# A change to a kernel

A Trainium2 kernel in raw Bass. Each change is traced through the code before it is run; then its result is given, and at the end why.

## The inputs

From the reference program:

~~~python
kernel_name = 'mk_seq_postln_d2_jaxref_r4_341c7e'
~~~

The reference program's inputs, by name, type and shape:

~~~text
L0_attn_x: float32 [4, 512, 512]
L0_attn_qk_w: float32 [512, 512]
L0_attn_vg_w: float32 [1024, 512]
L0_attn_o_w: float32 [512, 512]
L0_attn_a_w: float32 [16, 512]
L0_attn_b_w: float32 [16, 512]
L0_attn_b_bias: float32 [16]
L0_attn_beta_bias: float32 [16]
L0_attn_A_log: float32 [16]
L0_attn_dt_bias: float32 [16]
L0_attn_q_conv_w: float32 [256, 1, 4]
L0_attn_k_conv_w: float32 [256, 1, 4]
L0_attn_v_conv_w: float32 [512, 1, 4]
L0_ffn_gate_weight: float32 [8, 512]
L0_ffn_gate_up_weights: float32 [8, 704, 512]
L0_ffn_down_weights: float32 [8, 512, 352]
L0_ffn_shared_gate_up: float32 [1408, 512]
L0_ffn_shared_down: float32 [512, 704]
L1_attn_in_proj_w: float32 [2048, 512]
L1_attn_conv_w: float32 [1024, 4]
L1_attn_conv_b: float32 [1024]
L1_attn_x_proj_w: float32 [160, 1024]
L1_attn_dt_proj_w: float32 [1024, 128]
L1_attn_dt_proj_b: float32 [1024]
L1_attn_A_log: float32 [1024, 16]
L1_attn_D: float32 [1024]
L1_attn_out_proj_w: float32 [512, 1024]
L1_ffn_W_up: float32 [2048, 512]
L1_ffn_W_gate: float32 [2048, 512]
L1_ffn_W_down: float32 [512, 2048]
~~~

## The kernel

This version passes the check below. Parts that the changes do not touch are left out, as marked.

~~~python
from contextlib import ExitStack
import numpy as np
import concourse.bass as bass
from concourse import mybir
F32 = mybir.dt.float32
F32R = mybir.dt.float32r
U32 = mybir.dt.uint32
ALU = mybir.AluOpType
ACT = mybir.ActivationFunctionType
AX_X = mybir.AxisListType.X
ds = bass.ds
P = 128
B, T, D = 4, 512, 512
KT = D // P
NTOK = B * T
H, DK, DV = 16, 16, 32
CH = 16
NCH = T // CH
# ... lines 19 to 21 left out
NQKV = 8
NPROJ = 12
E, FE = 8, 352
# ... lines 25 to 32 left out
EPS_RMS = float(np.finfo(np.float32).eps)
# ... lines 34 to 42 left out
def build(nc, a, out):
    ctx = ExitStack()
    with ctx:
# ... lines 46 to 75 left out
        ar = sb("arena", [P, 47104])
        def view(at, size, pat=None, **kw):
            v = ar[:, at:at + size]
            return v.rearrange(pat, **kw) if pat else v
# ... lines 80 to 88 left out
        V = view(28672, 8192, "p (l c v) -> p l c v", l=TL, c=NCH)
        V16 = view(28672, 8192, "p (g n v) -> p g n v", g=HG, n=B * NCH)
# ... lines 91 to 99 left out
        PM = view(EX + 6144, 4096, "p (j l i) -> p j l i", j=CH, l=2 * TL)
        PT = view(12288, 4096, "p (j l i) -> p j l i", j=CH, l=2 * TL)
        ptmp = view(16384, 3600)
        KQX = view(EX, 4096, "p (s l w m) -> p s l w m", s=2, l=TL, w=2)
        KX, QX = KQX[:, :, :, 0], KQX[:, :, :, 1]
        TX = view(EX + 4096, 2048, "p (s l m) -> p s l m", s=2, l=TL)
        AX_ = view(EX + 6144, 2048, "p (s l m) -> p s l m", s=2, l=TL)
        KDX = view(EX + 8192, 2048, "p (s l m) -> p s l m", s=2, l=TL)
        tmpA = sb("tmpA", [P, 4, 512])
        dec = sb("dec", [P, 4, TL * NCH])
        bcol, nbg, gC, dcol = (dec[:, i].rearrange("p (l c) -> p l c", l=TL) for i in range(4))
        tA = tmpA[:].rearrange("p a t -> p (a t)")
        S = tA[:, 0:512].rearrange("p (s l v) -> p s l v", s=2, l=TL)
        R = tA[:, 512:1024].rearrange("p (s l v) -> p s l v", s=2, l=TL)
        Vn = tA[:, 1024:1536].rearrange("p (s l v) -> p s l v", s=2, l=TL)
        kst = tA[:, 1536:2048].rearrange("p (g w m) -> p g w m", g=HG, w=2)
        small = sb("small", [P, 64])
        cst = sb("cst", [P, a["cst"].shape[1]])
        c0 = [0]
        def const(n):
            c0[0] += n
            return cst[:, c0[0] - n:c0[0]]
# ... lines 122 to 128 stand in the diff
        dl16 = const(CH * CH).rearrange("p (j i) -> p j i", j=CH)
        iota8 = const(8)
        convw = const(NQKV * 4).rearrange("p (c j) -> p c j", c=NQKV)
        hp = const(4)
        wab = const(KT * 32).rearrange("p (k m) -> p k m", k=KT)
        gw = const(KT * E).rearrange("p (k e) -> p k e", k=KT)
        mamc = const(NDT * 6).rearrange("p (c j) -> p c j", c=NDT)
        mamd = const(NDT)
        malog = const(NDT * NS).rearrange("p (c n) -> p c n", c=NDT)
        epsc = sb("epsc", [P, 4])
        onesd = sb("onesd", [P, P])
        r_ix = sb("r_ix", [P, 4, 8], U32)
        dtb2 = sb("dtb2", [P, NDT])
        negA2 = sb("negA2", [P, NDT * NS])
        tsc = sb("tsc", [P, 24])
        negA = sb("negA", [H, 1])
        bb = sb("bb", [H, 1])
        psum = ctx.enter_context(nc.psum_tensor("psum", [P, 8, 512], F32))
        g_scr = scratch("g_scr", (B, P, 4 * T))
        v_tok = scratch("v_tok", (B, T, H * DV))
        o_fm = scratch("o_fm", (B, H * DV, T))
        m_scr = scratch("m_scr", (P, TL * T))
        t_scr = scratch("t_scr", (P, TL * T))
# ... lines 152 to 158 stand in the diff
        f_dh f_ds f_hh f_hl xh_ok xl_ok cl_ok tw_in th_ok tl_ok ab_ok sum_mm sc_ok tq_ok t_g t_u t_s
        t_up t_act t_dn ach2 dch2 dch3""".split()
        names += [f"f_gin{i}" for i in range(4)] + [f"f_din{i}" for i in range(4)] + ["cw_in0", "cw_in1"] + [f"bc_in{q}" for q in range(2)]
        names += [f"o_out{b}" for b in range(B)] + ["ol_in0", "ol_in1"]
        s = {n: sem(n) for n in names}
        lnsq = tmpA[:]
        lnstd = dec[:, 0:2].rearrange("p a t -> p (a t)")
        lnrs = dec[:, 2:4].rearrange("p a t -> p (a t)")
# ... lines 167 to 173 stand in the diff
        hs = view(32512, 1024, "p (s t) -> p s t", s=2)
        hu = view(33536, 1024, "p (s t) -> p s t", s=2)
        hc = view(34560, 1024, "p (s t) -> p s t", s=2)
        hm = view(35584, 1024, "p (s t) -> p s t", s=2)
        ha = view(36608, 1024, "p (s t) -> p s t", s=2)
        rt = view(37632, 256)
        r_e = rt[:, 0:32].rearrange("p (t e) -> p t e", t=4)
        r_top = rt[:, 32:64].rearrange("p (t e) -> p t e", t=4)
        r_ixf = rt[:, 64:96].rearrange("p (t e) -> p t e", t=4)
        r_m0 = rt[:, 96:128].rearrange("p (t e) -> p t e", t=4)
        r_m1 = rt[:, 128:160].rearrange("p (t e) -> p t e", t=4)
        r_sum = rt[:, 160:164]
        r_inv = rt[:, 164:168]
        r_lg = rt[:, 168:200].rearrange("p (t e) -> p t e", t=4)
        xpw = view(8192, NDT * (DTR + 2 * NS), "p (k m) -> p k m", k=NDT)
        dtw = view(9472, DI)
        cw = view(10496, 2048, "p (s w) -> p s w", s=2)
        xdt = view(12544, 512)
        bcs = view(13056, 512)
        xs = view(13568, 8192, "p (s c t) -> p s c t", s=2, c=NDT)
        dt = view(21760, 8192, "p (s c t) -> p s c t", s=2, c=NDT)
        du = view(29952, 4096, "p (c t) -> p c t", c=NDT)
        BC = view(34048, 4096, "p (r w n t) -> p r w n t", r=2, w=2, n=2)
        dB = view(38144, 4096, "p (s j t) -> p s j t", s=4, j=2)
        dA = view(42240, 2048, "p (s j t) -> p s j t", s=2, j=2)
        cacc = view(44288, 1024, "p (s t) -> p s t", s=2)
        spu = view(44288, 2048)
        spe = tmpA[:].rearrange("p c t -> p (c t)")
        tgu = [view(at, 4096, "p (c w m) -> p c w m", c=4, w=2) for at in GU_AT]
        tdn = [view(at, 4096, "p (c m) -> p c m", c=8) for at in DN_AT]
        tg = view(8192, 2048, "p (c m) -> p c m", c=4)
        ts = view(10240, 1024, "p (s t) -> p s t", s=2)
        tu = view(11264, 1024, "p (s t) -> p s t", s=2)
# ... lines 207 to 212 stand in the diff
            for b in range(B):
                u = b % 2
                if b >= 2:
                    sp.wait_ge(s["y_mm"], b - 1)
                sp.wait_ge(s[f"o_out{b}"], 16)
                sp.dma_start(ot[:, u], o_fm[b].rearrange("(k p) t -> p k t", p=P)).then_inc(s[f"ol_in{u}"], 16)
                sp.dma_start(gl[:, u].rearrange("p k t -> p (k t)"), g_scr[b]).then_inc(s[f"ol_in{u}"], 16)
                if b == 0:
                    sp.dma_start(wo, a["wo"]).then_inc(s["xl_in"], 16)
                    sp.dma_start(x, a["x"]).then_inc(s["xl_in"], 16)
            if STAGE == 1:
                sp.wait_ge(s["ln_done"], B)
                sp.dma_start(out, x).then_inc(s["out_done"], 16)
        def ln_act(act, q):
            square_act(act, q)
            root_act(act, q)
        def square_act(act, q):
            act.wait_ge(s["ln_c"], q + 1)
            nc.scalar.activation(lnsq, x[:, :, (q % B) * T:(q % B + 1) * T], ACT.Square).then_inc(s["ln_sq"], 1)
        def root_act(act, q):
            act.wait_ge(s["ln_var"], q + 1)
            nc.scalar.activation(lnstd, psum[:, 7], ACT.Sqrt, bias=epsc[:, 1:2]).then_inc(s["ln_std"], 1)
# ... lines 235 to 237 left out
        def center_dve(dve, q):
            v = nc.vector
            xb = x[:, :, (q % B) * T:(q % B + 1) * T]
            dve.wait_ge(s["ln_mean"], q + 1)
            v.tensor_tensor(xb, xb, psum[:, 7].unsqueeze(1).broadcast_to([P, KT, T]), ALU.subtract).then_inc(s["ln_c"], 1)
# ... lines 243 to 245 left out
        def root_inverse_dve(dve, q):
            dve.wait_ge(s["ln_std"], q + 1)
            nc.vector.reciprocal(lnrs, lnstd).then_inc(s["ln_c2"], 1)
        def apply_scale_dve(dve, q):
            xb = x[:, :, (q % B) * T:(q % B + 1) * T]
            dve.wait_ge(s["ln_c2"], q + 1)
            nc.vector.tensor_tensor(xb, xb, lnrs.unsqueeze(1).broadcast_to([P, KT, T]), ALU.mult).then_inc(s["ln_done"], 1)
# ... lines 253 to 255 left out
        def mean_pe(pe, q):
            mm = nc.tensor.matmul
            pe.wait_ge(s["x_ok"], q + 1)
            xb = x[:, :, (q % B) * T:(q % B + 1) * T]
            for k in range(KT):
                ins = mm(psum[:, 7], onesd[:], xb[:, k], start=(k == 0), stop=(k == KT - 1))
            ins.then_inc(s["ln_mean"], 1)
        def var_pe(pe, q):
            mm = nc.tensor.matmul
            pe.wait_ge(s["ln_sq"], q + 1)
            for k in range(KT):
                ins = mm(psum[:, 7], onesd[:], lnsq[:, k], start=(k == 0), stop=(k == KT - 1))
# ... lines 268 to 289 left out
        def scan_sync(sp):
            sp.wait_ge(s["y_mm"], 2 * B)
# ... lines 292 to 340 left out
        def moe_pool(pool):
# ... lines 342 to 345 left out
            with pool.Fori(0, B * NC0 // 2) as h:
                for u in range(2):
# ... lines 348 to 350 left out
                    nc.gpsimd.tensor_tensor(hm[:, u], hs[:, u], hu[:, u], ALU.mult).then_inc(s["f_m1"], 1)
# ... lines 352 to 354 left out
                    nc.gpsimd.tensor_tensor(ha[:, u], hm[:, u], hc[:, u], ALU.mult).then_inc(s["f_act"], 1)
        def scan_pool(pool):
            for b in range(B):
                for it in range(ITS):
# ... lines 359 to 362 left out
                    for q in range(4):
                        k, j = 4 * f + q, 4 * h + 2 * (q % 2)
                        pool.wait_ge(s["red_mm"], k + 1)
                        nc.gpsimd.tensor_tensor(dB[:, q], du[:, j:j + 2],
                                                BC[:, f % 2, 0, q // 2].unsqueeze(1).broadcast_to([P, 2, T]),
                                                ALU.mult).then_inc(s["db_ok"], 1)
        def ternary_pool(pool):
            pool.sem_inc(s["t_act"], 2)
            with pool.Fori(0, B * NC1 // 2) as h:
                for u in range(2):
# ... lines 373 to 376 left out
                    nc.gpsimd.tensor_tensor(ta[:, u], ts[:, u], tu[:, u], ALU.mult).then_inc(s["t_act"], 1)
# ... lines 378 to 385 left out
        def moe_act(act):
# ... lines 387 to 401 left out
            def round_x(b):
                if b >= 2:
                    act.wait_ge(s["y_mm"], B + b - 1)
# ... lines 405 to 420 left out
        def scan_act(act):
# ... lines 422 to 426 left out
            def first_tap(b, c):
# ... lines 428 to 432 left out
                nc.scalar.activation(cacc[:, c % 2], psum[:, 4 + c % 2], ACT.Identity, scale=mamc[:, c, 3:4],
                                     bias=mamc[:, c, 4:5]).then_inc(s["c_first"], 1)
# ... lines 435 to 447 left out
            def dt_in(b, c0):
                for c in (c0, c0 + 1):
                    act.wait_ge(s["dt_mm"], NDT * b + c + 1)
                    if b >= 2 and c == 0:
                        act.wait_ge(s["y_mm"], 2 * B + b - 1)
                    nc.scalar.activation(dt[:, b % 2, c], psum[:, 4 + c % 2], ACT.Identity, bias=dtb2[:, c:c + 1]).then_inc(s["dt_ok"], 1)
# ... lines 454 to 534 left out
        def ternary_act(act):
# ... lines 536 to 554 left out
            for b in range(B):
                act.wait_ge(s["y_mm"], 3 * B)
# ... lines 557 to 570 left out
        def route_dve(dve, b, ch):
# ... lines 572 to 579 left out
            io = iota8.unsqueeze(1).broadcast_to([P, 4, E])
# ... lines 581 to 585 left out
            ch.link(v.reciprocal(r_inv, r_sum))
            ch.link(v.tensor_tensor(r_m0, r_m0, r_e, ALU.mult))
            v.tensor_tensor(r_m1, r_m0, r_inv.unsqueeze(2).broadcast_to([P, 4, E]), ALU.mult).then_inc(s["rt_d"], 1)
# ... lines 589 to 594 left out
        def residual_only(dve, q):
            xb = x[:, :, (q % B) * T:(q % B + 1) * T]
            dve.wait_ge(s["y_mm"], q + 1)
            nc.vector.tensor_tensor(xb, xb, psum[:, 0:4], ALU.add).then_inc(s["x_ok"], 1)
# ... lines 599 to 645 left out
        def residual_dve(dve, q):
            xb = x[:, :, (q % B) * T:(q % B + 1) * T]
            dve.wait_ge(s["y_mm"], q + 1)
            nc.vector.tensor_tensor(xb, xb, psum[:, 0:4], ALU.add).then_inc(s["x_ok"], 1)
            dve.wait_ge(s["x_ok"], q + 1)
            ln_dve(dve, q)
        def scan_dve(dve):
# ... lines 653 to 656 left out
            def conv(b, c):
                dve.wait_ge(s["c_first"], NDT * b + c + 1)
                o, ps = cacc[:, c % 2], psum[:, 4 + c % 2]
                for j in (1, 2, 3):
                    ins = v.scalar_tensor_tensor(out=o[:, j:], in0=ps[:, 0:T - j], scalar=mamc[:, c, 3 - j:4 - j],
                                                 in1=o[:, j:], op0=ALU.mult, op1=ALU.add)
# ... lines 663 to 675 left out
            def times_dt(b, h):
                dve.wait_ge(s["sp_f"], 2 * b + h + 1)
                dve.wait_ge(s["c_sil"], NDT * b + 4 * h + 4)
                v.tensor_tensor(du[:, 4 * h:4 * h + 4], dt[:, b % 2, 4 * h:4 * h + 4], xs[:, b % 2, 4 * h:4 * h + 4],
                                ALU.mult).then_inc(s["du_ok"], 1)
            def scan(b, it, q):
# ... lines 682 to 684 left out
                for i in range(2):
                    v.tensor_tensor_scan(dB[:, q, i], dA[:, q % 2, i], dB[:, q, i], 0.0, ALU.mult, ALU.add).then_inc(s["sc"], 1)
                if k:
                    times_c(k - 1)
            def times_c(k):
# ... lines 690 to 693 left out
                v.tensor_tensor(dB[:, q], dB[:, q], BC[:, f % 2, 1, q // 2].unsqueeze(1).broadcast_to([P, 2, T]),
                                ALU.mult).then_inc(s["hc_ok"], 1)
            def gate(b, c):
                xc, yc = xs[:, b % 2, c], dt[:, b % 2, c]
                dve.wait_ge(s["ys_ok"], NDT * b + c + 1)
                v.scalar_tensor_tensor(out=yc, in0=xc, scalar=mamd[:, c:c + 1], in1=yc, op0=ALU.mult,
# ... lines 700 to 702 left out
                v.tensor_tensor(yc, yc, psum[:, 4 + c % 2], ALU.mult).then_inc(s["z_ok"], 1)
            def residual_tile(b, m):
# ... lines 705 to 707 left out
                else:
                    dve.wait_ge(s["y_mm"], 2 * B + b + 1)
                v.tensor_tensor(xb, xb, psum[:, OUT_BANK[m]], ALU.add).then_inc(s["res_ok" if m < 3 else "x_ok"], 1)
# ... lines 711 to 755 left out
        def ternary_dve(dve):
# ... lines 757 to 761 left out
            ch.link(v.tensor_scalar(mean, mean, D / (F1 * D), EPS_T, ALU.mult, ALU.add))
            ch.link(v.tensor_scalar(tsc[:, 15:18], mean, -1.0, None, ALU.mult))
            ch.link(v.tensor_scalar(tsc[:, 18:21], mean, 0.5, None, ALU.mult))
            ch.link(v.tensor_scalar(tsc[:, 21:24], mean, -0.5, None, ALU.mult))
# ... lines 766 to 787 left out
            def residual(b):
                q = 3 * B + b
                xb = x[:, :, b * T:(b + 1) * T]
                dve.wait_ge(s["y_mm"], q + 1)
                v.scalar_tensor_tensor(out=xb, in0=psum[:, 0:4], scalar=tsc[:, 17:18], in1=xb, op0=ALU.mult,
                                       op1=ALU.add).then_inc(s["x_ok"], 1)
# ... lines 794 to 808 left out
            dve.wait_ge(s["x_ok"], 4 * B)
# ... lines 810 to 824 left out
        def moe_pe(pe):
            mm = nc.tensor.matmul
            R = lambda v: v
            for b in range(B):
                def gate_up(n, u):
                    pe.wait_ge(s["f_gh"], n + 1)
                    for w, done, free in ((0, "f_g", "f_s"), (1, "f_u", "f_up")):
# ... lines 832 to 834 left out
                        for k in range(KT):
                            c = k * 256 + w * P
                            wh, wl = guh[:, u % 2, c:c + P], gul[:, u % 2, c:c + P]
                            mm(psum[:, 4 + w], wh, xh[:, b % 2, k], start=(k == 0), stop=False)
                            mm(psum[:, 4 + w], wh, xl[:, b % 2, k], start=False, stop=False)
                            ins = mm(psum[:, 4 + w], wl, xh[:, b % 2, k], start=False, stop=(k == KT - 1))
# ... lines 841 to 843 left out
                    mm(psum[:, 6], sel, cbh[0:E + 1, b], start=True, stop=False)
                    mm(psum[:, 6], sel, cbl[0:E + 1, b], start=False, stop=True).then_inc(s["f_c"], 1)
                def down(n, u, first=False, last=False):
                    pe.wait_ge(s["f_ds"], n + 5)
                    pe.wait_ge(s["f_hl"], n + 3)
                    for m in range(KT):
                        wh, wl = (v[:, u % 2, m * P:(m + 1) * P] for v in (dnh, dnl))
                        mm(psum[:, m], wh, hah[:, u % 2], start=first, stop=False)
                        mm(psum[:, m], wh, hal[:, u % 2], start=False, stop=False)
                        ins = mm(psum[:, m], wl, hah[:, u % 2], start=False, stop=last)
# ... lines 854 to 858 left out
                for i in range(PEEL):
                    n = NC0 * b + i
                    gate_up(n, i % 4)
                    if i == 1:
                        pe.wait_ge(s["x_ok"], B + b)
# ... lines 864 to 875 left out
                pe.drain().then_inc(s["y_mm"], 1)
            ln_pe(pe, 2 * B - 1)
        def scan_pe(pe):
            mm = nc.tensor.matmul
            pe.wait_ge(s["xw_in"], 32)
            def proj(kind, b, c, bank, done):
                n = slot_of(kind, b) + c // 2
                pe.wait_ge(s[f"cw_in{n % 2}"], 16 * (n // 2 + 1))
                for k in range(KT):
                    at = ((c % 2) * KT + k) * P
                    ins = mm(psum[:, bank], cw[:, n % 2, at:at + P], x[:, k, b * T:(b + 1) * T], start=(k == 0), stop=(k == KT - 1))
# ... lines 887 to 901 left out
            def bc_part(b, h):
                if h == 0:
# ... lines 904 to 906 left out
                    if b >= 3:
                        pe.wait_ge(s["x_ok"], 2 * B + b - 2)
                for k in range(4 * h, 4 * h + 4):
                    ins = mm(psum[0:2 * NS, 6], xpw[:, k, DTR:], xs[:, b % 2, k], start=(k == 0), stop=(k == NDT - 1))
                if h:
                    ins.then_inc(s["xp_mm"], 1)
            def xdt_part(b, h):
                if h == 0:
                    pe.wait_ge(s["xd_ok"], 2 * b + 1)
                for k in range(4 * h, 4 * h + 4):
                    ins = mm(psum[:, 6], xpw[:, k, 0:DTR], xs[:, b % 2, k], start=(k == 0), stop=(k == NDT - 1))
                if h:
                    ins.then_inc(s["xp_mm"], 1)
            def dt_tiles(b, c0):
# ... lines 921 to 924 left out
                for c in (c0, c0 + 1):
                    pe.wait_ge(s["dt_ok"], NDT * b + c + 1)
                    mm(psum[:, 4 + c % 2], dtw[:, c * P:(c + 1) * P], xdt, start=True, stop=True).then_inc(s["dt_mm"], 1)
            def sums(b, it, q):
# ... lines 929 to 933 left out
                for i in range(2):
                    ins = mm(psum[:, 2 * (q % 2) + i], ident, dB[:, q, i], start=(n == 0), stop=(n == NS - 1))
# ... lines 936 to 942 left out
            def output(b, m, h):
# ... lines 944 to 955 left out
                for k in range(4 * h, 4 * h + 4):
                    ins = mm(psum[:, OUT_BANK[m]], cw[:, n % 2, k * P:(k + 1) * P], dt[:, b % 2, k],
                             start=(k == 0), stop=(k == NDT - 1))
                if h:
                    ins.then_inc(s["cw_used"], 1)
                    pe.drain().then_inc(s["out_mm" if m < 3 else "y_mm"], 1)
# ... lines 962 to 1002 left out
        def ternary_pe(pe):
            mm = nc.tensor.matmul
            pe.wait_ge(s["x_ok"], 3 * B)
            pe.wait_ge(s["ab_ok"], 12)
            mm(psum[:, 7, 0:12], onesd[:], tsc[:, 0:12], start=True, stop=True).then_inc(s["sum_mm"], 1)
# ... lines 1008 to 1010 left out
            for b in range(B):
                pe.wait_ge(s["xl_ok"], B + b + 1)
                def down(c):
# ... lines 1014 to 1016 left out
                    for m in range(KT):
                        w = qdn[c // 8][:, c % 8, m * P:(m + 1) * P]
                        mm(psum[:, m], w, tah[c % 4], start=(c == 0), stop=False)
                        ins = mm(psum[:, m], w, tal[c % 4], start=False, stop=(c == NC1 - 1))
                    ins.then_inc(s["t_dn"], 1)
                for c in range(NC1):
# ... lines 1023 to 1025 left out
                    for w, done, free in ((0, "t_g", "t_s"), (1, "t_u", "t_up")):
                        pe.wait_ge(s[free], n + 1)
                        for k in range(KT):
                            wt = qgu[c // 4][:, c % 4, w, k * P:(k + 1) * P]
                            mm(psum[:, 4 + w], wt, txh[:, k], start=(k == 0), stop=False)
                            ins = mm(psum[:, 4 + w], wt, txl[:, k], start=False, stop=(k == KT - 1))
                        ins.then_inc(s[done], 1)
                    if c == 2:
                        pe.wait_ge(s["x_ok"], 3 * B + b)
# ... lines 1035 to 1042 left out
                pe.drain().then_inc(s["y_mm"], 1)
            ln_pe(pe, 4 * B - 1)
        @block.sync
        def _(sp):
# ... lines 1047 to 1057 left out
            for hg in range(HG):
                for h in range(8):
                    c = (hg * 8 + h) * DV
                    sp.dma_start(V16[16 * h:16 * h + 16, hg],
                                 v_tok[:, :, c:c + DV].rearrange("b (n j) v -> j (b n) v", j=CH)
# ... lines 1063 to 1078 left out
            sp.dma_start(MT.rearrange("p l t -> p (l t)"), t_scr).then_inc(s["t_in"], 16)
            sp.wait_ge(s["o_ok"], 2 + NCH)
# ... lines 1081 to 1085 left out
            if STAGE >= 4:
                ternary_sync(sp)
            sp.wait_ge(s["out_done"], 64 if STAGE == 4 else 16)
        @block.gpsimd
        def _(pool):
            ch = Chain(pool, s["pch"])
            nc.gpsimd.memset(epsc[:, 0:1], EPS_L2).then_inc(s["ini"], 1)
            nc.gpsimd.memset(epsc[:, 1:2], EPS_LN).then_inc(s["ini"], 1)
            nc.gpsimd.memset(epsc[:, 2:3], EPS_RMS).then_inc(s["ini"], 1)
            nc.gpsimd.memset(onesd[:], 1.0 / D).then_inc(s["ini"], 1)
            pool.wait_ge(s["consts"], 16)
            pool.wait_ge(s["bc_used"], 4 + 4 * B)
            pool.wait_ge(s["qs_ok"], NQKV * B)
            pool.wait_ge(s["g_out"], 16 * B)
            pool.wait_ge(s["vt_out"], 16 * B)
            def expand(dst, src, i, done):
                nc.gpsimd.tensor_tensor(dst.rearrange("p l (h j) -> p l h j", h=8),
                                        src[:, :, ds(i * CH, CH)].unsqueeze(2).broadcast_to([P, TL, 8, CH]),
                                        bmask.unsqueeze(1).unsqueeze(3).broadcast_to([P, TL, 8, CH]),
                                        ALU.mult).then_inc(done, 1)
            with pool.Fori(0, NCH // 2) as half:
                for u in range(2):
# ... lines 1108 to 1114 stand in the diff
                    pool.wait_ge(s["kt_mm"], c + u + 1)
                    expand(KX[:, u], KQ[:, 0], c + u, s["kx2_ok"])
                    expand(QX[:, u], QT, c + u, s["qx_ok"])
            for b in range(B):
                u = b % 2
                pool.wait_ge(s[f"ol_in{u}"], 32 * (b // 2 + 1))
                nc.gpsimd.tensor_tensor(gl[:, u], gl[:, u], ot[:, u], ALU.mult).then_inc(s["og_ok"], 1)
            if STAGE >= 2:
                moe_pool(pool)
            if STAGE >= 3:
                scan_pool(pool)
            if STAGE >= 4:
                ternary_pool(pool)
        @block.scalar
        def _(act):
            ch = Chain(act, s["ach"])
            act.wait_ge(s["ini"], 4)
            act.sem_inc(s["o_ok"], 2)
            act.wait_ge(s["consts"], 16)
            act.sem_inc(s["g_free"], 2)
            ch.link(nc.scalar.activation(small[0:H, 0:1], hp[0:H, 3:4], ACT.Exp))
            ch.link(nc.scalar.mul(negA[:], small[0:H, 0:1], -1.0))
            ch.link(nc.scalar.activation(bb[:], hp[0:H, 1:2], ACT.Identity, bias=hp[0:H, 2:3]))
            rw = rows[0:H]
            gt = [gst[0:H, i] for i in range(4)]
            for b in range(B):
                for c in range(NQKV + 1):
                    if c < NQKV:
# ... lines 1143 to 1145 left out
                        nc.scalar.activation(acc[:, c % 2], psum[:, 6 + c % 2], ACT.Identity,
                                             scale=convw[:, c, 3:4]).then_inc(s["first_ok"], 1)
                    if c == 2:
# ... lines 1149 to 1152 left out
                        ch.link(nc.scalar.activation(rw[:, 1], psum[0:H, 3], ACT.Sigmoid, bias=bb[:]))
                        ch.link(nc.scalar.activation(gt[0], psum[0:H, 2], ACT.Identity, bias=hp[0:H, 0:1]))
# ... lines 1155 to 1171 left out
                    if c == 6:
                        act.wait_ge(s["nrm_mm"], b + 1)
                        if b:
                            act.wait_ge(s["ab_used"], 2 + 2 * b)
                        nc.scalar.activation(tmpA[0:64, 3], psum[0:64, 0], ACT.Sqrt, bias=epsc[0:64, 0:1]).then_inc(s["std_ok"], 1)
                for i in range(4):
                    act.wait_ge(s["g_mm"], 8 * b + i + 1)
                    nc.scalar.activation(gst[:, i], psum[:, 4 + i % 2], ACT.Silu).then_inc(s["g_free"], 1)
                if b:
                    act.wait_ge(s["vt_out"], 16 * b)
                for i in range(4):
                    act.wait_ge(s["g_mm"], 8 * b + 4 + i + 1)
                    nc.scalar.copy(vtok[:, :, i * P:(i + 1) * P],
                                   psum[:, 4 + i % 2].rearrange("p (t c) -> p t c", t=4)).then_inc(s["g_free"], 1)
            with act.Fori(0, NCH // 2) as half:
                for u in range(2):
                    c = 2 * half
                    act.wait_ge(s["ks_mm"], c + u + 1)
                    act.wait_ge(s["o_ok"], c + u + 2)
                    nc.scalar.copy(kst, psum[:, 2 * u:2 * u + 2, 0:2 * P].rearrange("p g (w m) -> p g w m", w=2)).then_inc(s["kst_ok"], 1)
                    act.wait_ge(s["tr_mm"], c + u + 1)
                    nc.scalar.copy(Vn[:, u], psum[:, 6, 256:512].rearrange("p (l v) -> p l v", l=TL)).then_inc(s["vn_ok"], 1)
# ... lines 1194 to 1207 stand in the diff
                if b + 1 < B:
                    o_square(b + 1)
                    o_root(b + 1)
                if b:
                    route_exp(act, b - 1)
                square_act(act, b)
                if b:
                    route_out(act, b - 1)
                root_act(act, b)
            route_exp(act, B - 1)
            route_out(act, B - 1)
            if STAGE >= 2:
                moe_act(act)
            if STAGE >= 3:
                scan_act(act)
            if STAGE >= 4:
                ternary_act(act)
        @block.vector
        def _(dve):
            ch = Chain(dve, s["dch"])
            v = nc.vector
            gt = [gst[0:H, i] for i in range(4)]
# ... lines 1230 to 1239 left out
            for b in range(B):
                for c in range(NQKV):
# ... lines 1242 to 1244 left out
                    for j in (1, 2, 3):
                        ins = v.scalar_tensor_tensor(out=o[:, j:], in0=ps[:, 0:T - j], scalar=convw[:, c, 3 - j:4 - j],
                                                     in1=o[:, j:], op0=ALU.mult, op1=ALU.add)
# ... lines 1248 to 1255 left out
                    if c == 2:
# ... lines 1257 to 1260 left out
                        ch.link(v.tensor_scalar(rows[0:H, 1], rows[0:H, 1], 2.0, None, ALU.mult))
                    if c == 5:
                        dve.wait_ge(s["std_ok"], b + 1)
                        v.reciprocal(tmpA[0:64, 2], tmpA[0:64, 3]).then_inc(s["rinv_ok"], 1)
                for i in range(4):
                    dve.wait_ge(s["bc_mm"], 4 * b + i + 1)
                    dst = KQ[:, 1 - i // 2, (i % 2) * B + b]
                    v.scalar_tensor_tensor(out=dst, in0=qks[:, i], scalar=SCALE if i < 2 else 1.0,
                                           in1=psum[:, (i + 1) % 2], op0=ALU.mult, op1=ALU.mult).then_inc(s["bc_used"], 1)
                dve.wait_ge(s["bc_used"], 4 + 4 * (b + 1))
                for hg in range(HG):
# ... lines 1272 to 1275 left out
                    ch.link(v.tensor_tensor(a0, pa, smask, ALU.mult))
                    ch.link(v.tensor_tensor(a1, pa, a0, ALU.subtract))
                    ch.link(v.tensor_tensor_scan(LT[:, l], a0, delta, 0.0, ALU.mult, ALU.add))
                    ch.link(v.tensor_tensor_scan(gm, a0, a1, 0.0, ALU.mult, ALU.add))
                    ch.link(v.tensor_tensor(QT[:, l], KQ[:, 1, l], gm, ALU.mult))
                    ch.link(v.tensor_tensor(t3, gm, delta, ALU.mult))
                    c3 = "p (c i) -> p c i"
                    ch.link(v.tensor_reduce(nbg[:, l], t3.rearrange(c3, i=CH), AX_X, ALU.add))
                    ch.link(v.tensor_tensor(t3, pb, delta, ALU.mult))
                    ch.link(v.tensor_reduce(bcol[:, l], t3.rearrange(c3, i=CH), AX_X, ALU.add))
                    ch.link(v.scalar_tensor_tensor(out=nbg[:, l], in0=nbg[:, l], scalar=-1.0, in1=bcol[:, l],
                                                   op0=ALU.mult, op1=ALU.mult))
                    ch.link(v.tensor_tensor(LTB[:, l], LT[:, l], delta, ALU.subtract))
                    ch.link(v.tensor_copy(gC[:, l], gm.rearrange(c3, i=CH)[:, :, CH - 1]))
                    ch.link(v.tensor_copy(dcol[:, l], LT[:, l].rearrange(c3, i=CH)[:, :, CH - 1]))
                    v.tensor_tensor(LTB[:, l], LTB[:, l], pb, ALU.mult).then_inc(s["ab_used"], 1)
            dve.wait_ge(s["ab_used"], 2 + 2 * B)
            with dve.Fori(0, NCH // 2) as half:
                for u in range(2):
                    c = 2 * half
                    dve.wait_ge(s["g1_mm"], 2 + c + u + 1)
                    g = psum[:, u, 0:256].rearrange("p (l i) -> p l i", l=TL)
                    v.tensor_tensor(MT[:, :, ds((c + u) * CH, CH)], g[:, :, 0:CH], LTB[:, :, ds((c + u) * CH, CH)], ALU.mult)
                    v.tensor_tensor(AT[:, :, ds((c + u) * CH, CH)], g[:, :, CH:2 * CH], LT[:, :, ds((c + u) * CH, CH)],
                                    ALU.mult).then_inc(s["g_ev"], 1)
            dve.wait_ge(s["v_in"], 256)
            ch.link(v.tensor_tensor(V, V, bcol.unsqueeze(3).broadcast_to([P, TL, NCH, DV]), ALU.mult))
            dve.wait_ge(s["g_out"], 16 * B)
            dve.wait_ge(s["vt_out"], 16 * B)
            ch.link(v.tensor_copy(PT, dl16.unsqueeze(2).broadcast_to([P, CH, 2 * TL, CH])))
            dve.wait_ge(s["m_in"], 256)
            for i in range(1, CH):
                t = ptmp[:, 0:2 * TL * i * i].rearrange("p (l j m) -> p l j m", l=2 * TL, j=i)
                ch.link(v.tensor_tensor(t, PT[:, 0:i, :, 0:i].rearrange("p j l m -> p l j m"),
                                        PM[:, 0:i, :, i].rearrange("p m l -> p l m").unsqueeze(2).broadcast_to([P, 2 * TL, i, i]),
                                        ALU.mult))
                ch.link(v.tensor_reduce(PT[:, 0:i, :, i].rearrange("p j l -> p l j"), t, AX_X, ALU.add, negate=True))
            dve.sem_inc(s["pt_ok"], 1)
            dve.wait_ge(s["t_in"], 16)
            def expand(dst, src, i, done):
                v.tensor_tensor(dst.rearrange("p l (h j) -> p l h j", h=8),
                                src[:, :, ds(i * CH, CH)].unsqueeze(2).broadcast_to([P, TL, 8, CH]),
                                bmask.unsqueeze(1).unsqueeze(3).broadcast_to([P, TL, 8, CH]), ALU.mult).then_inc(done, 1)
            v.memset(S[:, 0], 0.0).then_inc(s["s_ok"], 1)
            with dve.Fori(0, NCH // 2) as half:
                for u in range(2):
                    c = 2 * half
                    i = c + u
                    dve.wait_ge(s["o_mm"], i + 1)
                    expand(TX[:, u], MT, i, s["tx_ok"])
                    expand(AX_[:, u], AT, i, s["ax_ok"])
                    dve.wait_ge(s["kst_mm"], i + 1)
                    p1 = psum[:, 6, 0:256].rearrange("p (l v) -> p l v", l=TL)
                    v.tensor_tensor(R[:, u], p1, nbg[:, :, ds(i, 1)].broadcast_to([P, TL, DV]), ALU.mult).then_inc(s["dvx"], 1)
                    dve.wait_ge(s["dvx"], 2 * i + 1)
                    v.tensor_tensor(R[:, u], R[:, u], V[:, :, ds(i, 1), :].rearrange("p l o v -> p l (o v)"), ALU.add).then_inc(s["r_ok"], 1)
                    dve.wait_ge(s["kt_mm"], 2 + i + 1)
                    v.tensor_tensor(KDX[:, u], psum[:, 4:6].rearrange("p s (l m) -> p (s l) m", m=P),
                                    dcol[:, :, ds(i, 1)].broadcast_to([P, TL, P]), ALU.mult).then_inc(s["kdx_ok"], 1)
                    dve.wait_ge(s["s_ok"], i + 1)
                    v.tensor_tensor(S[:, 1 - u], S[:, u], gC[:, :, ds(i, 1)].broadcast_to([P, TL, DV]), ALU.mult).then_inc(s["dvx"], 1)
                    dve.wait_ge(s["dvx"], 2 * i + 2)
                    dve.wait_ge(s["st_mm"], i + 1)
                    v.tensor_tensor(S[:, 1 - u], S[:, 1 - u], psum[:, 7, 0:256].rearrange("p (l v) -> p l v", l=TL),
                                    ALU.add).then_inc(s["s_ok"], 1)
                    dve.wait_ge(s["o_mm"], 2 + i + 1)
                    v.tensor_tensor(O[:, :, :, ds(i * CH, CH)], kst[:, :, 1].rearrange("p g (h i) -> p g h i", h=8),
# ... lines 1343 to 1353 stand in the diff
                    gated(b + 1)
                if b == 0:
                    dve.wait_ge(s["xl_in"], 32)
                residual_only(dve, b)
                if b:
                    route_dve(dve, b - 1, ch)
                center_dve(dve, b)
                if b:
                    route_rest(dve, b - 1)
                scale_dve(dve, b)
            route_dve(dve, B - 1, ch)
            route_rest(dve, B - 1)
            if STAGE >= 2:
                moe_dve(dve)
            if STAGE >= 3:
                scan_dve(dve)
            if STAGE >= 4:
                ternary_dve(dve)
        @block.tensor
        def _(pe):
            mm = nc.tensor.matmul
            pe.wait_ge(s["consts"], 16)
            pe.wait_ge(s["wload"], 48)
            pe.sem_inc(s["g1_mm"], 2)
            pe.sem_inc(s["o_mm"], 2)
# ... lines 1379 to 1385 left out
            for b in range(B):
                pe.wait_ge(s["xload"], 64)
                xb = xin[:, :, b * T:(b + 1) * T]
                def proj(c, bank, done):
                    for k in range(KT):
                        ins = mm(psum[:, bank], wproj[:, c, k], xb[:, k], start=(k == 0), stop=(k == KT - 1))
                    ins.then_inc(done, 1)
                def spread(hg):
# ... lines 1394 to 1397 left out
                    mm(psum[:, 2], selkT[0:H, hg], rows[0:H, 0], start=True, stop=True)
                    mm(psum[:, 3], selkT[0:H, hg], rows[0:H, 1], start=True, stop=True).then_inc(s["ab_mm"], 1)
                for c in range(NQKV):
                    pe.wait_ge(s["conv_ok"], NQKV * b + c + 1)
                    proj(c, 6 + c % 2, s["conv_mm"])
                    if c == 1:
                        pe.wait_ge(s["ab_used"], 2 + 2 * b)
                        for w in range(2):
                            for k in range(KT):
                                ins = mm(psum[0:H, 2 + w], wab[:, k, w * H:(w + 1) * H], xb[:, k], start=(k == 0), stop=(k == KT - 1))
                        ins.then_inc(s["gt_mm"], 1)
                    if c == 5:
                        pe.wait_ge(s["sq_ok"], b + 1)
                        pe.wait_ge(s["bc_used"], 4 + 4 * b)
                        for i in range(4):
                            ins = mm(psum[32 * (i // 2):32 * (i // 2) + 32, 0], selk[:, i % 2], sq[:, i], start=(i % 2 == 0), stop=(i % 2 == 1))
                        ins.then_inc(s["nrm_mm"], 1)
                pe.wait_ge(s["rinv_ok"], b + 1)
                for i in range(4):
# ... lines 1417 to 1419 left out
                    mm(psum[:, (i + 1) % 2], selkT[r:r + 32, i % 2], tmpA[r:r + 32, 2], start=True, stop=True).then_inc(s["bc_mm"], 1)
# ... lines 1421 to 1432 left out
            with pe.Fori(0, NCH // 2) as half:
                for u in range(2):
# ... lines 1435 to 1437 left out
                    for l in range(TL):
                        ins = mm(psum[:, u, l * 32:(l + 1) * 32], KX[:, u, l], KQ[:, :, l, ds((c + u) * CH, CH)], start=True, stop=True)
                    ins.then_inc(s["g1_mm"], 1)
            with pe.Fori(0, NCH // 2) as half:
                for u in range(2):
# ... lines 1443 to 1446 left out
                    pe.wait_ge(s["o_ok"], i + 1)
                    pe.wait_ge(s["s_ok"], i + 1)
                    for l in range(TL):
                        q = DV * (l % B)
                        ins = mm(psum[q:q + DV, 2 * u + l // B, 0:2 * P], S[:, u, l], KQX[:, u, l].rearrange("p w m -> p (w m)"),
# ... lines 1452 to 1459 left out
                    pe.wait_ge(s["kst_ok"], i + 1)
                    pe.wait_ge(s["o_ok"], i + 2)
                    for g in range(HG):
                        ins = nc.tensor.transpose(psum[:, 6, g * P:(g + 1) * P], kst[:, g, 0], ident)
                    ins.then_inc(s["kst_mm"], 1)
                    keys_t(range(4, TL)).then_inc(s["kt_mm"], 1)
                    pe.wait_ge(s["r_ok"], i + 1)
                    pe.wait_ge(s["tx_ok"], i + 1)
                    for l in range(TL):
                        ins = mm(psum[:, 6, 256 + l * DV:256 + (l + 1) * DV], TX[:, u, l], R[:, u, l], start=True, stop=True)
                    ins.then_inc(s["tr_mm"], 1)
                    pe.wait_ge(s["vn_ok"], i + 1)
                    pe.wait_ge(s["kdx_ok"], 1 + i + 1)
                    for l in range(TL):
                        ins = mm(psum[:, 7, l * DV:(l + 1) * DV], KDX[:, u, l], Vn[:, u, l], start=True, stop=True)
                    ins.then_inc(s["st_mm"], 1)
                    pe.wait_ge(s["ax_ok"], i + 1)
                    for l in range(TL):
                        q = DV * (l % B)
                        ins = mm(psum[q:q + DV, 6, l // B * P:(l // B + 1) * P], Vn[:, u, l], AX_[:, u, l], start=True, stop=True)
                    ins.then_inc(s["o_mm"], 1)
            def mean_squares(b):
# ... lines 1482 to 1492 stand in the diff
                pe.wait_ge(s["on2"], 4 * (b + 1))
                pe.wait_ge(s["xl_in"], 32)
                if b:
                    pe.wait_ge(s["x_ok"], b)
                for m in range(KT):
# ... lines 1498 to 1503 stand in the diff
                if b:
                    weights_pe(pe, b - 1)
                var_pe(pe, b)
            logits_pe(pe, B - 1)
            weights_pe(pe, B - 1)
            if STAGE >= 2:
                moe_pe(pe)
            if STAGE >= 3:
                scan_pe(pe)
            if STAGE >= 4:
                ternary_pe(pe)
def kernel(**inp):
    import concourse.bacc as bacc
    from concourse.bass_utils import run_bass_kernel_spmd as run
    g = {k: np.asarray(v) for k, v in inp.items()}
    f = np.float32
    def tiles(w):
        r, c = w.shape
        return np.ascontiguousarray(w.reshape(r // P, P, c // P, P).transpose(3, 0, 2, 1))
    def lhs(w):
        return np.ascontiguousarray(w.T.reshape(w.shape[1] // P, P, w.shape[0]).transpose(1, 0, 2))
    def flat(v):
        return v.reshape(P, -1)
    p = np.arange(P)
    tok = np.arange(T)
    selk = np.zeros((P, 2, 32), f)
    selkT = np.zeros((P, 2, P), f)
    for c in range(2):
        for h in range(8):
            selk[16 * h:16 * h + 16, c, 8 * c + h] = 1
# ... lines 1534 to 1540 stand in the diff
    iota8 = np.broadcast_to(np.arange(E, dtype=f), (P, E))
    conv = np.concatenate([g["L0_attn_q_conv_w"], g["L0_attn_k_conv_w"], g["L0_attn_v_conv_w"]])[:, 0]
    convw = conv.reshape(NQKV, P, 4).transpose(1, 0, 2)
    hp = np.zeros((P, 4), f)
    for i, n in enumerate(("L0_attn_dt_bias", "L0_attn_b_bias", "L0_attn_beta_bias", "L0_attn_A_log")):
        hp[:H, i] = g[n]
    mamc = np.concatenate([g["L1_attn_conv_w"], g["L1_attn_conv_b"][:, None], g["L1_attn_dt_proj_b"][:, None]],
                          axis=1).reshape(NDT, P, 6).transpose(1, 0, 2)
# ... lines 1549 to 1558 stand in the diff
    }
    gu_w = g["L0_ffn_gate_up_weights"]
    sh = g["L0_ffn_shared_gate_up"]
    fs = sh.shape[0] // 2
    rows_all = NC0 * P
    gate = np.zeros((rows_all, D), f)
    up = np.zeros((rows_all, D), f)
    down = np.zeros((rows_all, D), f)
    gate[:E * FE] = gu_w[:, :FE].reshape(E * FE, D)
    up[:E * FE] = gu_w[:, FE:].reshape(E * FE, D)
    down[:E * FE] = g["L0_ffn_down_weights"].transpose(0, 2, 1).reshape(E * FE, D)
    gate[E * FE:E * FE + fs] = sh[:fs]
    up[E * FE:E * FE + fs] = sh[fs:]
    down[E * FE:E * FE + fs] = g["L0_ffn_shared_down"].T
    def gate_up(gt, upw, n):
        t = np.stack([gt.reshape(n, P, KT, P), upw.reshape(n, P, KT, P)])
        return t.transpose(1, 4, 3, 0, 2)
    gu0 = np.zeros((NC0, P, GUW), f)
    gu0[:, :, :2 * D] = gate_up(gate, up, NC0).reshape(NC0, P, 2 * D)
    own = np.minimum(np.arange(rows_all) // FE, E).reshape(NC0, P)
    for e in range(E + 1):
        gu0[:, e, 2 * D:] = own == e
    wu, wg, wd = g["L1_ffn_W_up"], g["L1_ffn_W_gate"], g["L1_ffn_W_down"]
    gu1 = np.stack([wu.reshape(NC1, P, KT, P), wg.reshape(NC1, P, KT, P)]).transpose(4, 1, 0, 3, 2).reshape(P, -1)
    dn1 = np.ascontiguousarray(wd.T).reshape(NC1, P, D).transpose(1, 0, 2).reshape(P, -1)
    arrays.update({
        "gu0": gu0,
        "dn0": down.reshape(NC0, P, D),
        "inw": tiles(g["L1_attn_in_proj_w"]).reshape(P, 8, 1024),
        "outw": lhs(g["L1_attn_out_proj_w"]).reshape(P, NDT, KT, P).transpose(0, 2, 1, 3).reshape(P, KT, 1024),
        "xpw": lhs(g["L1_attn_x_proj_w"]),
        "dtw": lhs(g["L1_attn_dt_proj_w"]).reshape(P, DI),
# ... lines 1591 to 1594 left out
    arrays = {n: np.ascontiguousarray(v) for n, v in arrays.items()}
    aps = {n: nc.dram_tensor(f"in_{n}", v.shape, mybir.dt.from_np(v.dtype), kind="ExternalInput").ap()
# ... lines 1597 to 1601 left out
    return np.ascontiguousarray(y.transpose(2, 1, 0)).reshape(B, T, D)
~~~

## The check

Each version is built for the chip and then run in the instruction-level simulator with its race detector on. The run must end, and the outputs must be finite and agree with the reference within bounds. A version can fail by a data race, a semaphore race, a deadlock, NaN or inf, wrong values, a read of memory that it has not written, or a refusal by the build. The simulator fills memory that was never written with NaN and refuses most reads of bytes that still belong to an earlier tile.

## Change 1, to the kernel above

~~~diff
--- before.py
+++ after.py
@@ -122,7 +122,7 @@
         ident = const(P)
         selk = const(2 * 32).rearrange("p (c h) -> p c h", c=2)
         selkT = const(2 * P).rearrange("p (c m) -> p c m", c=2)
-        bones = const(P)
+        headsum = const(KT * H).rearrange("p (k h) -> p k h", k=KT)
         delta = const(T)
         smask = const(T)
         bmask = const(8)
@@ -152,7 +152,7 @@
         names = """consts xload wload conv_mm first_ok conv_ok qs_ok g_mm g_free g_out vt_out ab_mm gt_mm gt_a gt_d
         gt_row sq_ok nrm_mm std_ok rinv_ok bc_mm bc_used ab_used dch ach pch ini kx_ok g1_mm g_ev m_out
         m_in t_out t_in v_in pt_ok kx2_ok qx_ok tx_ok ax_ok kt_mm kdx_ok ks_mm r_ok tr_mm vn_ok st_mm
-        s_ok o_mm o_ok osq_ok ostd_ok og_ok ms_mm kst_ok kst_mm xl_in on2 orv y_mm x_ok ln_mean ln_c
+        s_ok o_mm o_ok osq_ok ostd_ok og_ok ms_mm kst_ok kst_mm xl_in on2 orv hr_in obc_mm y_mm x_ok ln_mean ln_c
         ln_c2 ln_sq ln_var ln_std ln_done out_done dvx lg_mm rt_d rt_a rt_mm cb_ok ci f_du f_g f_u f_c
         f_s f_up f_cb f_m1 f_act xw_in cw_used c_mm c_first c_ok c_sil xp_mm xd_ok bc_out dt_mm dt_ok
         sp_a sp_d sp_f du_ok out_mm res_ok da_ok db_ok sc hc_ok red_mm ys_ok y_ok z_mm z_ok f_gh f_gs
@@ -167,7 +167,8 @@
         ot = view(37888, 4096, "p (s k t) -> p s k t", s=2, k=KT)
         gl = view(41984, 4096, "p (s k t) -> p s k t", s=2, k=KT)
         osq = view(34560, 2048, "p (k t) -> p k t", k=KT)
-        ostd = view(20480, 2048, "p (k t) -> p k t", k=KT)
+        ostd = view(20480, T)
+        headrow = view(20480 + T, KT * P, "p (k m) -> p k m", k=KT)
         wo = view(23808, 2048, "p (k m) -> p k m", k=KT)
         gu = view(25856, 4 * GUW, "p (s w) -> p s w", s=4)
         dn = view(30464, 4 * D, "p (s w) -> p s w", s=4)
@@ -207,6 +208,7 @@
         ta = view(12288, 1024, "p (s t) -> p s t", s=2)
         bc_scr = scratch("bc_scr", (B, 2 * NS, T))
         def attn_post_sync(sp):
+            sp.dma_start(headrow[0:H].rearrange("p k m -> p (k m)"), a["headrow"]).then_inc(s["hr_in"], 16)
             for b in range(B):
                 sp.dma_start(o_fm[b].rearrange("(g v) t -> v g t", v=DV),
                              O[DV * b:DV * b + DV].rearrange("p g h t -> p (g h) t")).then_inc(s[f"o_out{b}"], 16)
@@ -1108,7 +1110,7 @@
                     c = 2 * half
                     pool.wait_ge(s["g1_mm"], c + u + 1)
                     expand(KX[:, u], KQ[:, 0], c + u, s["kx_ok"])
-            pool.wait_ge(s["t_in"], 16)
+            pool.wait_ge(s["g1_mm"], 2 + NCH)
             with pool.Fori(0, NCH // 2) as half:
                 for u in range(2):
                     c = 2 * half
@@ -1194,14 +1196,13 @@
             def o_square(b):
                 act.wait_ge(s[f"ol_in{b % 2}"], 32 * (b // 2 + 1))
                 if b:
-                    act.wait_ge(s["ms_mm"], 4 * b)
+                    act.wait_ge(s["ms_mm"], b)
                 nc.scalar.activation(osq, ot[:, b % 2], ACT.Square).then_inc(s["osq_ok"], 1)
             def o_root(b):
                 if b:
-                    act.wait_ge(s["on2"], 4 * b)
-                for j in range(4):
-                    act.wait_ge(s["ms_mm"], 4 * b + j + 1)
-                    nc.scalar.activation(ostd[:, j], psum[:, 4 + j % 2], ACT.Sqrt, bias=epsc[:, 2:3]).then_inc(s["ostd_ok"], 1)
+                    act.wait_ge(s["on2"], KT * b)
+                act.wait_ge(s["ms_mm"], b + 1)
+                nc.scalar.activation(ostd[0:H], psum[0:H, 4], ACT.Sqrt, bias=epsc[0:H, 2:3]).then_inc(s["ostd_ok"], 1)
             o_square(0)
             o_root(0)
             for b in range(B):
@@ -1343,11 +1344,11 @@
                                     psum[:, 6, 0:256].rearrange("p (g h i) -> p g h i", g=HG, h=8), ALU.add).then_inc(s["o_ok"], 1)
             def gated(b):
                 dve.wait_ge(s["og_ok"], b + 1)
-                for j in range(4):
-                    dve.wait_ge(s["ostd_ok"], 4 * b + j + 1)
-                    v.reciprocal(ostd[:, j], ostd[:, j]).then_inc(s["orv"], 1)
-                    dve.wait_ge(s["orv"], 4 * b + j + 1)
-                    v.tensor_tensor(ot[:, b % 2, j], ostd[:, j], gl[:, b % 2, j], ALU.mult).then_inc(s["on2"], 1)
+                dve.wait_ge(s["ostd_ok"], b + 1)
+                v.reciprocal(ostd[0:H], ostd[0:H]).then_inc(s["orv"], 1)
+                for j in range(KT):
+                    dve.wait_ge(s["obc_mm"], KT * b + j + 1)
+                    v.tensor_tensor(ot[:, b % 2, j], psum[:, 4 + (j + 1) % 2], gl[:, b % 2, j], ALU.mult).then_inc(s["on2"], 1)
             gated(0)
             for b in range(B):
                 if b + 1 < B:
@@ -1482,11 +1483,21 @@
                 pe.wait_ge(s["osq_ok"], b + 1)
                 if b == 0:
                     pe.wait_ge(s["kdx_ok"], 1 + NCH)
-                for j in range(4):
-                    if 4 * b + j >= 2:
-                        pe.wait_ge(s["ostd_ok"], 4 * b + j - 1)
-                    mm(psum[:, 4 + j % 2], bones, osq[:, j], start=True, stop=True).then_inc(s["ms_mm"], 1)
+                if b:
+                    pe.wait_ge(s["on2"], KT * b)
+                for j in range(KT):
+                    ins = mm(psum[0:H, 4], headsum[:, j], osq[:, j], start=(j == 0), stop=(j == KT - 1))
+                ins.then_inc(s["ms_mm"], 1)
+            def spread_inverse(b):
+                pe.wait_ge(s["orv"], b + 1)
+                if b == 0:
+                    pe.wait_ge(s["hr_in"], 16)
+                for j in range(KT):
+                    if j >= 2:
+                        pe.wait_ge(s["on2"], KT * b + j - 1)
+                    mm(psum[:, 4 + (j + 1) % 2], headrow[0:H, j], ostd[0:H], start=True, stop=True).then_inc(s["obc_mm"], 1)
             mean_squares(0)
+            spread_inverse(0)
             for b in range(B):
                 if b + 1 < B:
                     mean_squares(b + 1)
@@ -1498,6 +1509,8 @@
                     for k in range(KT):
                         ins = mm(psum[:, m], wo[:, k, m * P:(m + 1) * P], ot[:, b % 2, k], start=(k == 0), stop=(k == KT - 1))
                 ins.then_inc(s["y_mm"], 1)
+                if b + 1 < B:
+                    spread_inverse(b + 1)
                 if b:
                     logits_pe(pe, b - 1)
                 mean_pe(pe, b)
@@ -1534,7 +1547,12 @@
             for r in (0, 32):
                 selkT[r + 8 * c + h, c, 16 * h:16 * h + 16] = 1
     delta = (p[:, None] % CH == tok[None] % CH).astype(f)
-    bones = (p[:, None] // DV == p[None] // DV).astype(f) * f(1 / DV)
+    headsum = np.zeros((P, KT, H), f)
+    headrow = np.zeros((H, KT, P), f)
+    for k in range(KT):
+        for m in range(P):
+            headsum[m, k, (k * P + m) // DV] = 1 / DV
+            headrow[(k * P + m) // DV, k, m] = 1
     smask = np.broadcast_to((tok % CH != 0).astype(f), (P, T))
     bmask = (p[:, None] // CH == np.arange(8)[None]).astype(f)
     dl16 = np.broadcast_to(np.eye(CH, dtype=f).reshape(1, -1), (P, CH * CH))
@@ -1549,10 +1567,11 @@
     mamd = g["L1_attn_D"].reshape(NDT, P).T
     malog = g["L1_attn_A_log"].reshape(NDT, P, NS).transpose(1, 0, 2)
     cst = np.concatenate([flat(np.ascontiguousarray(v)) for v in (
-        np.eye(P, dtype=f), selk, selkT, bones, delta, smask, bmask, dl16, iota8, convw, hp,
+        np.eye(P, dtype=f), selk, selkT, headsum, delta, smask, bmask, dl16, iota8, convw, hp,
         lhs(np.concatenate([g["L0_attn_a_w"], g["L0_attn_b_w"]])), lhs(g["L0_ffn_gate_weight"]), mamc, mamd, malog)], axis=1)
     arrays = {
         "cst": cst,
+        "headrow": headrow.reshape(H, KT * P),
         "x": lhs(g["L0_attn_x"].reshape(NTOK, D)),
         "wproj": tiles(np.concatenate([g["L0_attn_qk_w"], g["L0_attn_vg_w"]])),
         "wo": lhs(g["L0_attn_o_w"]),
~~~

### Trace

1. Hunks in order.
- Constants: `bones` (128 columns) becomes `headsum` (KT*H = 64 columns).
- Semaphores: `hr_in` and `obc_mm` are added.
- Views: `ostd` shrinks to 20480..20992, and `headrow` takes 20992..21504.
- `attn_post_sync`: a DMA into `headrow[0:H]`, `hr_in` +16.
- Pool: the wait on `t_in` becomes `g1_mm >= 2 + NCH`.
- - ACT: `o_square` and `o_root` count `ms_mm` once per b, and `o_root` reads `psum[0:H, 4]`.
- DVE: `gated` does one reciprocal, then four multiplies from banks 5, 4, 5, 4.
- PE: `mean_squares` accumulates in bank 4; `spread_inverse` is new and is called before the loop and after each `y_mm`.
- Host: `headsum` and `headrow` arrays.

2. Constant layout. The host order is eye, selk, selkT, headsum, delta; the `const` calls give ident, selk, selkT, headsum, delta. `flat(headsum)` is 4*16 = 64 columns in (k h) order, equal to `const(KT * H)`. `cst` takes its width from the array. `headrow` is reshaped to [16, 512], and the DMA side `"p k m -> p (k m)"` on 16 partitions is [16, 512]. The new loop variables k and m leave `p` and `tok` intact.

3. Arithmetic. `ot` holds feature k*P+p on partition p, so its head is (k*P+p)//32. `headsum[m, k, head] = 1/32`; accumulating over k with start at j=0 and stop at j=3 gives each of 16 rows its mean square. lhsT is [128, 16], rhs [128, 512], out [16, 512] in one bank. ACT gives sqrt(ms + eps) and DVE inverts it. The spread has lhsT [16, 128], rhs [16, 512], out [128, 512], with a single 1 in each output's contraction. Rows 0:16 of `ostd` are all written before the read, and no other rows are read. Values agree with the old block average.

4. Operand legality. The multiply has one PSUM input and one SBUF input on VectorE, and the PSUM page allows one. ACT reads `psum[0:H, 4]` in fp32 with bias `epsc[0:H, 2:3]`. Both spread operands start at partition 0. All are legal.

5. Bank 4/5 trace, b=0. `mean_squares(0)` waits `osq_ok` 1 and `kdx_ok` 1+NCH, so DVE's last read of banks 4:6 is over. It writes bank 4. ACT reads bank 4 (`ostd_ok` 1), DVE inverts (`orv` 1), PE waits `orv` 1 and `hr_in` 16. j=0 writes bank 5; j=1 writes bank 4, whose ACT reader finished before `orv`. j=2 waits `on2 >= 1` (bank 5 read); j=3 waits `on2 >= 2` (bank 4 read).

6. b=1. Could `mean_squares(1)` hit bank 4 while DVE reads j=3? It waits `on2 >= 4`. This also covers j=2 in bank 5, so `spread_inverse(1)` at j=0 is free; j=1 in bank 4 is behind `orv >= 2`, hence behind ACT's read; j=2 waits `on2 >= 5`, j=3 waits 6. For b=3 the values are 12, 4, 13, 14. The same relation holds each trip.

7. `ostd` reuse. ACT overwrites it for b=1 after `on2 >= 4`; the fourth multiply waited `obc_mm` 4, so all PE reads of `ostd` are complete. `osq`: `o_square(1)` waits `ms_mm >= 1`, now incremented by the last of four accumulating matmuls, which complete in order. `ot` overwritten by `gated`: the square read it before `osq_ok`, then `ms_mm`, `ostd_ok`; Pool's read is covered by `og_ok`.

8. Is there a cycle? PE: ms(0), spread(0), ms(1), y(0), spread(1), mean(0), var(0), ms(2). DVE: gated(0), gated(1), residual(0). gated(1) needs spread(1), which is after y(0); y(0) needs only `on2` 4 and `xl_in`. PE's mean(0) needs `x_ok` 1 from residual(0), reached once spread(1) is served. ACT's root(1) needs `ms_mm` 2 and `on2` 4, both earlier.
For b=1: the sync load of slot 0 for batch 2 waits `y_mm` 1, fulfilled; ms(2) needs `osq_ok` 3, after ACT root_act(0), served by var(0). y(1) needs `x_ok` 1 and `on2` 8, then spread(2) feeds gated(2), and DVE has already finished its b=0 items. At b=3 no spread is called; gated(3) was fed by spread(3) after y(2). Totals: `orv` 4, `obc_mm` 16, `on2` 16. No cycle.

9. `headrow` bytes. Who used 20992..21504 before? They sit in the old `ostd` area, so later users are the same; the reads by PE end before `on2` 16, which PE waits for before y(3). For earlier users, `sp.wait_ge(s["o_ok"], 2 + NCH)` precedes the post part, as far as printed (lines 1081 to 1085 are left out). The last `o_ok` increment follows every DVE expand of MT and AT and every scan matmul. `hr_in` has one DMA and a wait for its full 16.

10. The Pool wait. Which accesses did `t_in` cover? Writes to KX and QX slots, and reads of KQ and QT. The last g1 matmul read KX before `g1_mm` reached 2+NCH, so the KX overwrite is safe. The first two `kt_mm` waits probably pass from an initial increment, so the expands may now run during the PT solve.
Where is EX? Its line is left out, but PM ends at EX+10240, and an arena of 47104 is consistent with EX = 36864, just above V (28672..36864). Wherever it lies, KQX is EX..EX+4096 and PM starts at EX+6144, so `m_in` does not touch it. With EX = 36864, PT (12288..16384), `ptmp` (16384..19984) and V are also apart.

11. Pool's read of QT. DVE wrote it before `ab_used`, while Pool waits directly only for `bc_used`. g1 matmuls alternate between banks 0 and 1, so those of c >= 2 must follow `g_ev` of c-2; the wait would be in omitted lines 1435 to 1437. Every printed `g_ev` increment stands after `dve.wait_ge(s["ab_used"], 2 + 2 * B)`, so `g1_mm` full carries QT. Nothing may overwrite QT or KQ before the scan, since the scan itself reads them after `t_in`.

12. PE transposes keys into banks 4 and 5. ACT's copies from those banks feed `vt_out`, which Pool waited for before `kx2_ok`. The state matmuls still wait `s_ok`, incremented by DVE after `t_in`, so banks 0 to 3 are not entered early, and O, MT and TX stay behind `t_in`.

13. Remaining places. `g1_mm` has only PE increments and 2+NCH is its final value. `logits_pe` and `weights_pe` banks are left out; the PE order of norm matmuls before logits is retained, but bank 4/5 use there cannot be seen. About 170 semaphores stay under the 256 on the core, of which some are reserved.

14. Weighing. No fault was found in the printed code. The riskiest new access is Pool's earlier write of KX/QX and read of QT, closed by `pool.wait_ge(s["g1_mm"], 2 + NCH)` together with the `g_ev` chain; next is bank 4 reuse, closed by `pe.wait_ge(s["on2"], KT * b)`. The residual risk lies in omitted aliases and router banks. The forecast is a pass.

Verdict before the run: it passes the check (chance of passing: 83 in 100).

### Result

The version passed the check.

## Why change 1 passed

A near version failed with a data race:

~~~text
RaceCondition: Single-core race (core 0)
WRITE(arena) without proper synchronization with prior op READ(arena) which is PE instruction #577, but this WRITE is only synchronized with PE instructions through #576.
Prior Instruction I-8663 :  PE Matmult out=[dt.float32@psum_set:[[4096, 128], [1, 32]]] in=[dt.float32@arena_set:R[PE_tmp_8661][[47104, 128], [4096, 2], [1, 16]], dt.float32@arena_set+36864:[[47104, 128], [1, 128]]] start_tensor_calc=True stop_tensor_calc=True tile_size=(128, 128) tile_position=(0, 0) 
[cut]
~~~

From that version to this one:

~~~diff
--- before.py
+++ after.py
@@ -1111,4 +1111,5 @@
                     pool.wait_ge(s["g1_mm"], c + u + 1)
                     expand(KX[:, u], KQ[:, 0], c + u, s["kx_ok"])
+            pool.wait_ge(s["g1_mm"], 2 + NCH)
             with pool.Fori(0, NCH // 2) as half:
                 for u in range(2):
~~~

The riskiest edit takes away Pool's `pool.wait_ge(s["t_in"], 16)`, which stood between the last g1 matmuls and Pool's second round of writes to `KX`. `pool.wait_ge(s["g1_mm"], 2 + NCH)` replaces it. PE starts `g1_mm` at 2 and adds one per chunk, so that value means all NCH = 32 chunks have been read.

The near version has no wait there. Pool's last wait in the first loop is `c + u + 1` = 32, which proves only chunks 0 to 29. Chunk 30 may still be reading slot 0 when Pool writes `KX[:, 0]` again. The message fits: the PE read is at arena+36864, is 128 wide, and writes 32 columns at the start of bank 0. That is l = 0, u = 0. The write is ordered only through PE #576, one short of #577.

The rule comes from the message and the code: a slot's writer must be ordered behind its last reader, here by a wait for a count that the reader raises. In the old kernel `t_in` gave this order, likely through the omitted matrix store and load, after `g_ev`.

The new bank 4 and 5 traffic is ordered by `orv` and by the `on2` waits of `mean_squares` and `spread_inverse`.

On a chip. No chip run of this version is shown, and a pass in the simulator leaves that open.

The trace in hindsight. The forecast was right. Step 10 decided it: the full `g1_mm` count makes the KX overwrite safe. The near run confirms that hazard, and its offset agrees with the guess EX = 36864.

Step 1 is false: "called before the loop and after each `y_mm`". In the loop it is guarded by `if b + 1 < B`, so three of four; step 8 has it right. Step 13 is false: "About 170 semaphores". The printed names come to 156.

Step 10's initial `kt_mm` increment, step 11's `g_ev` wait and steps 9 and 13 on aliases and router banks rested on left-out lines. The pass settles these doubts for the simulator only.

To carry over. When a wait before a second loop over the same double-buffered slots is moved or replaced, compute what the first loop's last wait proves: if it lags two chunks, the new wait must prove each slot's last read before that slot is written, directly or through another count.
